# A change to a kernel

A Trainium2 kernel in Tile for eight cores. Each change is traced through the code before it is run; then its result is given, and at the end why.

## The inputs

From the reference program:

~~~python
kernel_name = 'mk_flamingo_gated_d1_seqx_r4_ed549a'
~~~

The reference program's inputs, by name, type and shape, before any split over the cores:

~~~text
x: bfloat16 [4, 512, 256]
ctx_1024: bfloat16 [4, 512, 256]
g_xattn: bfloat16 [1]
g_ffn: bfloat16 [1]
L0_ffn_gate_w: bfloat16 [16, 256]
L0_ffn_up_w: bfloat16 [16, 1024, 256]
L0_ffn_up_b: bfloat16 [16, 1024]
L0_ffn_gw: bfloat16 [16, 1024, 256]
L0_ffn_gb: bfloat16 [16, 1024]
L0_ffn_down_w: bfloat16 [16, 256, 1024]
L0_ffn_down_b: bfloat16 [16, 256]
L0_ffn_sh_gate_w: bfloat16 [512, 256]
L0_ffn_sh_up_w: bfloat16 [512, 256]
L0_ffn_sh_down_w: bfloat16 [256, 512]
~~~

## The kernel

This version passes the check below. Parts that the changes do not touch are left out, as marked.

~~~python
import numpy as np
import ml_dtypes
from contextlib import ExitStack
import concourse.bass as bass
import concourse.tile as tile
from concourse import mybir
F32 = mybir.dt.float32
BF = mybir.dt.bfloat16
I32 = mybir.dt.int32
F16 = mybir.dt.float16
Alu = mybir.AluOpType
Act = mybir.ActivationFunctionType
BIG = 1.0e30
W = 16
SH = (24, 18, 12, 6, 0)
HP = 20
NT = 287
HR = 144
RS = 34
DS = 33
CM = 64
CH = [(0, 32), (32, 96), (96, 160), (160, 224), (224, 288)]
def input_shard_spec():
    b = ("core_a", "core_b")
    e = ("core_a", "core_b", "hbm")
    s = {"x": (b, None, None), "ctx_1024": (b, None, None)}
    for n in ("up_w", "gw", "down_w"):
        s["L0_ffn_" + n] = (e, None, None)
    for n in ("up_b", "gb", "down_b"):
        s["L0_ffn_" + n] = (e, None)
    return s
def apx(t, off, dims, p0=0, np_=None):
    a = t[:]
    ps = a.ap[0][0]
    n = a.ap[0][1] if np_ is None else np_
    return bass.AP(a.tensor, a.offset + p0 * ps + off, [[ps, n]] + dims)
def kernel(tc, ins, outs):
    nc = tc.nc
    with ExitStack() as es:
        body(tc, nc, ins, outs, es)
def body(tc, nc, ins, outs, es):
    def pool(name, bufs=1, **k):
        return es.enter_context(tc.tile_pool(name=name, bufs=bufs, **k))
    PS = bass.MemoryType.PSUM
    cst = pool("cst")
    wtp = pool("wtp")
    dram = pool("dram", space=bass.MemoryType.DRAM)
    V, S, G, T, SP = nc.vector, nc.scalar, nc.gpsimd, nc.tensor, nc.sync
    x, ctx = ins["x"], ins["ctx_1024"]
    big_cm = tc.tile_pool(name="big", bufs=1)
    pre_cm = tc.tile_pool(name="pre", bufs=1)
    big, pre = big_cm.__enter__(), pre_cm.__enter__()
    Ct = cst.tile([128, 4, 256], BF, name="Ct")
    Xt = pre.tile([128, 4, 256], BF, name="Xt")
    identb = cst.tile([128, 128], BF, name="identb")
    gb = cst.tile([128, 2], BF, name="gxb")
    tg = cst.tile([128, 2], F32, name="tg")
    eps = cst.tile([128, 1], F32, name="eps")
    junk = cst.tile([128, 1], F32, name="junk")
    onef = pre.tile([128, 128], F32, name="onef")
    oneh = pre.tile([128, 512], BF, name="oneh")
    R = big.tile([64, NT + 1, RS], F32, name="R")
    mm = big.tile([128, 17, 2, HR], F16, name="mm")
    P = big.tile([128, 18, 1 + HR], F16, name="P")
    E = big.tile([64, 32], I32, name="E")
    M = [big.tile([64, DS], F32, name="M%d" % i) for i in range(2)]
    Db = [pre.tile([64, CM, DS], F32, name="Db%d" % i) for i in range(3)]
    padt = pre.tile([64, 512], F32, name="padt")
    DD = dram.tile([2, 288 + 64, 512], F32, name="DD")
    dd = DD[:]
    s6 = pre.tile([128, 4, 6], F32, name="s6")
    m2 = pre.tile([128, 4, 2], F32, name="m2")
    psum_ = pre.tile([128, 4, 128], F32, name="psum_")
    sqj = pre.tile([128, 256], BF, name="sqj")
    sqs = pre.tile([128, 4], F32, name="sqs")
    qn = pre.tile([128, 2, 4, 3], F32, name="qn")
    ve = pre.tile([128, 4], F32, name="ve")
    rv = pre.tile([128, 4], F32, name="rv")
    sb = pre.tile([128, 4], F32, name="sb")
    pc = pre.tile([128, 2, 3, 4, 3], BF, name="pc")
    er = pre.tile([128, 2, 2, 4, 3], F32, name="er")
    aug = pre.tile([128, 2, 4, 3, 6], BF, name="aug")
    dg = pre.tile([128, 4, 128], F32, name="dg")
    xT = pre.tile([128, 2, 512], BF, name="xT")
    cT = pre.tile([128, 2, 512], BF, name="cT")
    cTr = pre.tile([128, 2, 512], BF, name="cTr")
    xA = pre.tile([18, 512], BF, name="xA")
    cA = pre.tile([18, 512], BF, name="cA")
    cAr = pre.tile([18, 512], BF, name="cAr")
    sB = pre.tile([128, 512], F32, name="sB")
    sB0 = pre.tile([64, 512], F32, name="sB0")
    rows = [pre.tile([128, 512], F32, name="rows%d" % i) for i in range(2)]
    Draw = [pre.tile([64, CM, W], F32, name="Draw%d" % i) for i in range(3)]
    idf = pre.tile([128, 128], F32, name="idf")
    mtp_cm = tc.tile_pool(name="mtp", bufs=1)
    mtp = mtp_cm.__enter__()
    psd_cm = tc.tile_pool(name="psd", bufs=2, space=PS)
    pst_cm = tc.tile_pool(name="pst", bufs=1, space=PS)
    psd, pst = psd_cm.__enter__(), pst_cm.__enter__()
    def mms(p, ck, d, ks):
        r0, r1 = CH[ck]
        n = r1 - r0
        h = 32 if ck == 0 else 64
        for k in ks:
            np_ = 128 if k < 2 else 18
            base = k * 512 if k < 2 else 0
            tA = ((cT, cTr)[d] if k < 2 else (cA, cAr)[d])
            tB = xT if k < 2 else xA
            r = apx(tB, base + (511 if d else 0), [[-1 if d else 1, 512]], 0, np_)
            T.matmul(out=p[h * d:h * d + n], lhsT=apx(tA, base + r0, [[1, n]], 0, np_), rhs=r, start=(k == 0), stop=(k == 2))
    def dout(ck, d, eng):
        r0, r1 = CH[ck]
        n = r1 - r0
        h = 32 if ck == 0 else 64
        dst = bass.AP(dd.tensor, dd.offset + (d * 352 + r0) * 512, [[512, n], [2 * 512 + W, 32], [1, W]])
        eng.dma_start(out=dst, in_=rows[ck % 2][h * d:h * d + n, :].rearrange("p (l j) -> p l j", j=W))
    def din(ck, d, eng):
        r0, r1 = CH[ck]
        n = r1 - r0
        src = bass.AP(dd.tensor, dd.offset + (d * 352 + r0) * 512, [[W, 32], [512, n], [1, W]])
        eng.dma_start(out=Draw[ck % 3][32 * d:32 * d + 32, 0:n, :], in_=src)
    def dcalc(ck):
        p = psd.tile([128, 512], F32, name="pd")
        for d in range(2):
            mms(p, ck, d, range(3))
        o = rows[ck % 2]
        S.activation(out=o[:], in_=p[:], func=Act.Relu, scale=-1.0)
        G.tensor_tensor(out=o[:], in0=o[:], in1=sB[:], op=Alu.mult)
    def dchunk(ck, calc=True):
        if calc:
            dcalc(ck)
        for f in (dout, din):
            for d in range(2):
                f(ck, d, SP)
    def dsqrt(ck):
        r0, r1 = CH[ck]
        n = r1 - r0
        dr, db = Draw[ck % 3], Db[ck % 3]
        for q in range(2):
            S.activation(out=apx(db, q * (DS + 1) + 1, [[2 * DS, n // 2], [2, W]]), in_=apx(dr, q * W, [[2 * W, n // 2], [1, W]]),
                         func=Act.Sqrt)
    def put(E, i, k, n, p, rep):
        o = apx(aug, i * 72 + k, [[6, 12], [1, n]])
        s_ = apx(pc, (i * 3 + p) * 12, [[1, 12], [0 if rep else 12, n]])
        E.tensor_copy(out=o, in_=s_)
    ET = mybir.EngineType
    man = ExitStack()
    man.enter_context(tc.manual_schedule(engines={ET.PE, ET.Activation, ET.SP, ET.DVE}))
    manp = ExitStack()
    manp.enter_context(tc.manual_schedule(engines={ET.Pool}))
    if True:
        SP.dma_start(out=Xt[:], in_=x[0].rearrange("(c p) d -> p c d", p=128))
        S.dma_start(out=identb[:], in_=nc.inline_tensor(np.eye(128).astype(ml_dtypes.bfloat16), name="identb")[:, :])
        S.dma_start(out=Ct[:], in_=ctx[0].rearrange("(c p) d -> p c d", p=128))
        V.memset(eps[:], 1e-5)
        V.memset(oneh[:], 1.0)
        V.memset(onef[:], 1.0)
        S.activation(out=junk[:], in_=eps[:], func=Act.Sqrt)
        G.memset(padt[:], BIG)
        G.memset(R[:, 1:, 0:1], BIG)
# ... lines 161 to 164 left out
        for i, n in enumerate(("g_xattn", "g_ffn")):
            g = ins[n]
            SP.dma_start(out=gb[:, i:i + 1], in_=bass.AP(g[:].tensor, g[:].offset, [[0, 128], [1, 1]]))
        pw = pst.tile([128, 512], F32, name="pw")
        def warm(n):
            for _ in range(n):
                T.matmul(out=pw[:], lhsT=oneh[:, 0:128], rhs=oneh[:], start=True, stop=True)
        ptr = {}
        def transp(i, src):
            for k in range(2):
                ptr[i, k] = p = pst.tile([128, 512], BF, name="ptr%d%d" % (i, k))
                for c in range(4):
                    T.transpose(p[:, c * 128:(c + 1) * 128], src[:, c, k * 128:(k + 1) * 128], identb[:])
# ... lines 178 to 183 left out
        V.tensor_scalar(out=ve[:], in0=m2[:, :, 1], scalar1=1e-5, scalar2=None, op0=Alu.add)
        G.memset(qn[:, 1, :, 2], 1.0)
        for c in range(4):
            if c < 2:
                G.tensor_tensor(out=psum_[:, 2 * c:2 * c + 2, :], in0=Ct[:, 2 * c:2 * c + 2, 0:128], in1=Ct[:, 2 * c:2 * c + 2, 128:256], op=Alu.add)
        S.copy(out=xT[:, 0, :], in_=ptr[0, 0][:])
        S.activation(out=sqj[:], in_=Ct[:, 0, :], func=Act.Square, accum_out=sqs[:, 0:1])
        S.activation(out=qn[:, 0, :, 1], in_=m2[:, :, 1], func=Act.Sqrt, bias=eps[:])
        for c in range(1, 4):
            S.activation(out=sqj[:], in_=Ct[:, c, :], func=Act.Square, accum_out=sqs[:, c:c + 1])
        V.tensor_scalar(out=qn[:, 0, :, 0], in0=m2[:, :, 0], scalar1=-1.0, scalar2=None, op0=Alu.mult)
        V.reciprocal(out=rv[:], in_=ve[:])
        V.tensor_copy(out=xT[:, 1, :], in_=ptr[0, 1][:])
        warm(2)
        transp(1, Ct)
        V.tensor_scalar(out=qn[:, 0, :, 1], in0=qn[:, 0, :, 1], scalar1=-0.5, scalar2=None, op0=Alu.mult)
        V.scalar_tensor_tensor(out=rv[:], in0=rv[:], scalar=256.0, in1=m2[:, :, 1], op0=Alu.mult, op1=Alu.mult)
        V.reciprocal(out=sb[:], in_=qn[:, 0, :, 1])
        V.tensor_tensor(out=qn[:, 0, :, 2], in0=qn[:, 0, :, 1], in1=rv[:], op=Alu.mult)
        V.tensor_reduce(out=qn[:, 1, :, 0], in_=psum_[:], axis=mybir.AxisListType.X, op=Alu.add)
        V.tensor_copy(out=pc[:, 0, 0], in_=qn[:, 0])
        G.tensor_tensor(out=dg[:], in0=apx(idf, 0, [[0, 4], [1, 128]]), in1=apx(sb, 0, [[1, 4], [0, 128]]), op=Alu.mult)
        V.tensor_copy(out=qn[:, 1, :, 1], in_=sqs[:])
        V.tensor_tensor(out=er[:, 0, 0], in0=qn[:, 0], in1=pc[:, 0, 0], op=Alu.subtract)
        V.tensor_copy(out=pc[:, 1, 0], in_=qn[:, 1])
        V.tensor_copy(out=pc[:, 0, 1], in_=er[:, 0, 0])
        V.tensor_tensor(out=er[:, 1, 0], in0=qn[:, 1], in1=pc[:, 1, 0], op=Alu.subtract)
        V.tensor_tensor(out=er[:, 0, 1], in0=er[:, 0, 0], in1=pc[:, 0, 1], op=Alu.subtract)
        V.tensor_copy(out=pc[:, 1, 1], in_=er[:, 1, 0])
        V.tensor_copy(out=pc[:, 0, 2], in_=er[:, 0, 1])
        V.tensor_tensor(out=er[:, 1, 1], in0=er[:, 1, 0], in1=pc[:, 1, 1], op=Alu.subtract)
        put(V, 1, 5, 1, 0, False)
        put(V, 1, 3, 2, 0, False)
        V.tensor_copy(out=pc[:, 1, 2], in_=er[:, 1, 1])
# ... lines 218 to 223 left out
        p0 = [psd.tile([128, 512], F32, name="pd") for d in range(2)]
        warm(2)
        mms(p0[0], 0, 0, (0,))
        psb = pst.tile([128, 512], F32, name="psb")
        T.matmul(out=psb[:], lhsT=onef[:], rhs=dg[:].rearrange("p c n -> p (c n)"), start=True, stop=True)
        S.copy(out=sB0[0:32], in_=psb[0:32])
        S.copy(out=sB0[32:64], in_=apx(psb, 511, [[-1, 512]], 32, 32))
        pa = [pst.tile([128, 512], BF, name="ptr0%d" % i)[0:18] for i in range(2)]
# ... lines 232 to 234 left out
        V.tensor_copy(out=xA[:], in_=pa[0])
        V.tensor_copy(out=cA[:], in_=pa[1])
        V.tensor_copy(out=apx(cAr, 511, [[-1, 512]]), in_=pa[1])
        mms(p0[0], 0, 0, (1,))
        mms(p0[1], 0, 1, (0, 1))
        for d in range(2):
            mms(p0[d], 0, d, (2,))
            V.scalar_tensor_tensor(out=rows[0][32 * d:32 * d + 32], in0=p0[d][32 * d:32 * d + 32], scalar=0.0, in1=sB0[32 * d:32 * d + 32],
                                   op0=Alu.min, op1=Alu.mult)
            dout(0, d, (SP, S)[d])
        S.mul(out=sB[0:64], in_=psb[0:64], mul=-1.0)
        S.mul(out=sB[64:128], in_=apx(psb, 511, [[-1, 512]], 64, 64), mul=-1.0)
# ... lines 247 to 263 left out
        G.memset(Db[2][32:33, :, 0:1], BIG)
        G.memset(mm[64:128, :, :, NT - HR:HR], 0.0)
        dsqrt(1)
        dchunk(2)
    pst_cm.__exit__(None, None, None)
    raw_cm = tc.tile_pool(name="raw", bufs=2)
    psw_cm = tc.tile_pool(name="psw", bufs=2, space=PS)
    raw, psw = raw_cm.__enter__(), psw_cm.__enter__()
    wts, wload = weights(nc, ins, wtp, raw, psw, identb)
    Dkr = {t: Db[ck % 3][:, t - r0, :] for ck, (r0, r1) in enumerate(CH) for t in range(r0, r1)}
    shm = [0] + list(range(31))
    rvm = [31 - i for i in range(32)]
    def scan_y(t):
        V.tensor_tensor_scan(out=R[:, t + 1, 1:34], data0=M[(t // 2) % 2][:], data1=Dkr[t], initial=BIG, op0=Alu.min, op1=Alu.add)
    def scan_z(t):
        V.tensor_tensor_scan(out=R[:, t + 1, 1:34], data0=R[:, t, 0:33], data1=Dkr[t], initial=BIG, op0=Alu.min, op1=Alu.add)
    def pairmin(t):
        V.tensor_tensor(out=apx(M[(t // 2) % 2], 1, [[2, W]]), in0=apx(R, t * RS + 1, [[2, W]]),
                        in1=apx(R, t * RS + 3, [[2, W]]), op=Alu.min)
    def choices(t0, t1):
        n = t1 - t0
        up = apx(R, t0 * RS + 3, [[2, 16], [RS, n]])
        dg = apx(R, t0 * RS + 1, [[2, 16], [RS, n]])
        lf = apx(R, (t0 + 1) * RS + 1, [[2, 16], [RS, n]])
        g = t0 // HR
        mL, mD = (mm[64 * g:64 * g + 64, g:g + 16, k, t0 - HR * g:t1 - HR * g] for k in range(2))
        if t1 == NT:
            tm = [mtp.tile([64, 16, n], F32, name="cmin%d" % i) for i in range(2)]
            V.tensor_tensor(out=tm[0][:], in0=dg, in1=up, op=Alu.min)
            V.tensor_tensor(out=tm[1][:], in0=lf, in1=up, op=Alu.min)
            V.tensor_tensor(out=mL, in0=lf, in1=tm[0][:], op=Alu.is_lt)
            V.tensor_tensor(out=mD, in0=dg, in1=tm[1][:], op=Alu.is_le)
        else:
            f = [mtp.tile([64, 16, 48], F32, name="cf%d" % i, bufs=1) for i in range(3)]
            h = [mtp.tile([64, 16, 48], F16, name="ch%d" % i, bufs=2) for i in range(3)]
            f = [v[:, :, 0:n] for v in f]
            h = [v[:, :, 0:n] for v in h]
            G.tensor_tensor(out=f[1], in0=dg, in1=lf, op=Alu.subtract)
            G.tensor_tensor(out=f[2], in0=up, in1=lf, op=Alu.subtract)
            G.tensor_tensor(out=f[0], in0=dg, in1=up, op=Alu.subtract)
            for i in (1, 2, 0):
                S.activation(out=h[i], in_=f[i], func=Act.Sign)
                S.activation(out=h[i], in_=h[i], func=Act.Relu)
            G.tensor_tensor(out=mL, in0=h[1], in1=h[2], op=Alu.mult)
            G.tensor_tensor(out=h[0], in0=h[0], in1=h[1], op=Alu.add)
            S.activation(out=mD, in_=h[0], func=Act.Relu, scale=-1.0, bias=1.0)
    ends = [48, 96, 144, 192, 232, 254, 270, NT]
    K = None
    pairmin(0)
    scan_y(0)
    t0 = 0
    for t in range(0, NT - 1, 2):
        scan_z(t + 1)
        V.stream_shuffle(out=M[(t // 2 + 1) % 2][:, 0:1], in_=R[:, t + 1, 33:34], mask=shm)
        pairmin(t + 2)
        if t + 3 < NT:
            V.stream_shuffle(out=R[:, t + 3, 0:1], in_=R[:, t + 2, 33:34], mask=shm)
        scan_y(t + 2)
        if t + 2 in (36, 72):
# ... lines 323 to 327 left out
        if t + 2 == 40:
            K = consts(nc, cst, ins, tg)
        if t + 2 == CH[0][1]:
            dsqrt(2)
        if t + 2 in range(54, 190, 12):
            next(wload, None)
        if t + 2 == 150:
            for g in range(2):
                S.copy(out=P[64 * g:64 * g + 64, g, :], in_=K["row"][64 * g:64 * g + 64, :])
            G.memset(P[0:64, 1:18, 0:1], 0.0)
            G.memset(E[:], 0)
        if t + 2 == 232:
            S.activation(out=tg[:], in_=gb[:], func=Act.Tanh)
            S.activation(out=junk[:], in_=eps[:], func=Act.Sqrt)
        if t + 2 in ends:
            choices(t0, t + 2)
            t0 = t + 2
    choices(ends[-2], NT)
    x1 = cst.tile([128, 2, 256], F32, name="x1")
    for cm in (psw_cm, raw_cm, psd_cm, mtp_cm, pre_cm):
        cm.__exit__(None, None, None)
    with ExitStack() as es2:
        def pool2(name, bufs=1, **k):
            return es2.enter_context(tc.tile_pool(name=name, bufs=bufs, **k))
        backtrack(tc, nc, ins, pool2, K, R, mm, Ct, x1, shm, rvm, P, E)
    big_cm.__exit__(None, None, None)
    moe(tc, nc, ins, outs, pool, K, x1, wts, identb, man, manp)
def const(nc, pool, name, arr, dtype=F32, eng=None):
    arr = np.ascontiguousarray(arr)
    t = pool.tile(list(arr.shape), dtype, name=name)
    (eng or nc.gpsimd).dma_start(out=t[:], in_=nc.inline_tensor(arr, name="k_" + name)[tuple(slice(None) for _ in arr.shape)])
    return t
def consts(nc, bt, ins, tg):
    N = NT
    SP, S, G = nc.sync, nc.scalar, nc.gpsimd
    f = np.float32
    K = {}
    def c(name, arr, dtype=F32):
        K[name] = const(nc, bt, name, arr, dtype, SP)
# ... lines 367 to 373 left out
    c("key", np.broadcast_to(key, (64, N + 1)).astype(np.float16), F16)
    kk = 2.0 * np.arange(1, 2 * HR + 1).reshape(2, 1, 1, HR) - np.array([0.0, 1.0]).reshape(1, 1, 2, 1)
    c("key2", np.broadcast_to(kk, (2, 64, 2, HR)).reshape(128, 2, HR).astype(np.float16), F16)
    rw = np.arange(-2, HR - 1)[None, :] + np.repeat([0, HR], 64)[:, None]
    c("row", rw.astype(np.float16), F16)
    so = np.zeros((64, 3), f)
# ... lines 380 to 391 left out
    K["hmask"] = bt.tile([32, 256], F16, name="hmask")
    SP.dma_start(out=K["hmask"][:], in_=hmd[bass.ds(half, 1), :, :].rearrange("o p q -> (o p) q"))
    K["Xo"] = bt.tile([128, 2, 256], BF, name="Xo")
    SP.dma_start(out=K["Xo"][:], in_=ins["x"][0, bass.ds(half * 256, 256), :].rearrange("(c p) d -> p c d", p=128))
    K["tg"] = tg
    identf = const(nc, bt, "identf", np.eye(128, dtype=f), eng=SP)
# ... lines 398 to 404 left out
    K["selA"] = bt.tile([80, 130], BF, name="selA")
# ... lines 406 to 413 left out
    for i in range(6):
        z = 0x4B000000 if i >= 3 else 0
        s_ = SH[i] if i < 5 else 0
        t_, n_ = k_ << s_, np.where(k_ > 0, (k_ << s_) - 1, 0) | 0x80000000
        tb[:, i] = np.stack([z ^ t_, z ^ n_] + [np.full(128, z)] * 3, 1)
# ... lines 419 to 424 left out
    inf = np.zeros((128, 2, 16, 5)); inf[..., 0] = np.arange(128)[:, None, None]; inf[..., 1] = np.arange(16)
    c("info", inf.astype(NB), BF)
    K["identf"] = identf
    K["ones"] = bt.tile([32, 128], F16, name="ones")
    nc.vector.memset(K["ones"][:], 1.0)
    K["junk"] = bt.tile([128, 1], F32, name="junk2")
    K["eps"] = bt.tile([128, 1], F32, name="eps2")
    nc.gpsimd.memset(K["eps"][:], 1e-5)
    K["st"] = bt.tile([128, 2, 6], F32, name="st2")
    K["mv"] = bt.tile([128, 2, 2], F32, name="mv2")
    K["rs"] = bt.tile([128, 2], F32, name="rs2")
    return K
def backtrack(tc, nc, ins, pool, K, R, mm, Ct, x1, shm, rvm, P, E):
    PS = bass.MemoryType.PSUM
    V, S, G, T, SP = nc.vector, nc.scalar, nc.gpsimd, nc.tensor, nc.sync
    bt = pool("bt")
    N = NT
    prio, cw1, cw2, so, codes, ic, hmask, Xo, ones = (K[k] for k in ("prio", "cw1", "cw2", "so", "codes", "ic", "hmask", "Xo", "ones"))
    gx = K["tg"][:, 0:1]
    X = mybir.AxisListType.X
    qq = [bt.tile([128, 2, HR], F16, name="qq%d" % i) for i in range(2)]
    Gt = bt.tile([64, 1 + N], I32, name="Gt")
    hl = bt.tile([64, 2], F32, name="hl")
    br = bt.tile([32, 18], F32, name="br")
    C = bt.tile([32, 36], F32, name="C")
    sq = [bt.tile([32, 32], F32, name="sq%d" % i) for i in range(2)]
    sqt = [bt.tile([32, 32], F32, name="sqt%d" % i) for i in range(2)]
    gm = bt.tile([32, 1], F32, name="gm")
    Wt = bt.tile([32, 36], F32, name="Wt")
    oh = bt.tile([32, 36], F32, name="oh")
    wm = bt.tile([32, 1], F32, name="wm")
    inj = bt.tile([64, 16], F32, name="inj")
    ib = bt.tile([32, 16], F32, name="ib")
    jk = bt.tile([32, 36], F32, name="jk")
    xc = bt.tile([32, 2], F32, name="xc")
    xs = bt.tile([32, 1], F32, name="xs")
    se = bt.tile([128, 3, 16], F32, name="se")
    sx = bt.tile([128, 1], F32, name="sx")
    cu = bt.tile([64, 16, 2, N], F16, name="cu")
    Mx = bt.tile([64, 16, 1 + N], F16, name="Mx")
    Dl = bt.tile([64, 16, 1 + N], F16, name="Dl")
    Ef = bt.tile([64, 32], I32, name="Ef")
    cur = bt.tile([64, 17], F32, name="cur")
    meet = []
    def m(fn, *a, **k):
        meet.append(lambda: fn(*a, **k))
    def allred(i, src, dst, op):
        m(V.tensor_reduce, out=sq[i][:, 0:1], in_=src, axis=X, op=op)
        m(V.transpose, out=sqt[i][:], in_=sq[i][:])
        m(V.tensor_reduce, out=sq[i][0:1, 1:2], in_=sqt[i][0:1, :], axis=X, op=op)
        m(V.stream_shuffle, out=dst, in_=sq[i][:, 1:2], mask=[0] * 32)
    rb = apx(br, 15, [[-1, 16]])
    m(V.stream_shuffle, out=br[:, 0:16], in_=apx(R, N * RS + 3, [[2, 16]], 32, 32), mask=rvm)
    m(V.stream_shuffle, out=br[:, 16:18], in_=apx(R, (N - 1) * RS + 33, [[-RS, 2]], 32, 32), mask=rvm)
    m(V.stream_shuffle, out=hl[:], in_=R[:, N - 1:N + 1, 33], mask=shm)
    m(V.memset, hl[0:1, :], BIG)
    m(V.tensor_tensor, out=C[:, 0:16], in0=apx(R, N * RS + 3, [[2, 16]], 0, 32), in1=rb, op=Alu.add)
    m(V.tensor_tensor, out=C[:, 16:32], in0=apx(R, N * RS + 1, [[2, 16]], 0, 32), in1=rb, op=Alu.add)
    m(V.tensor_tensor, out=C[:, 32:34], in0=hl[0:32, :], in1=br[:, 15:17], op=Alu.add)
    m(V.tensor_tensor, out=C[:, 34:36], in0=hl[0:32, :], in1=br[:, 16:18], op=Alu.add)
    m(V.memset, sq[0][:], BIG)
    m(V.memset, sq[1][:], 0.0)
    allred(0, C[:], gm[:], Alu.min)
    m(V.scalar_tensor_tensor, out=Wt[:], in0=C[:], scalar=gm[:], in1=prio[:], op0=Alu.is_equal, op1=Alu.mult)
    allred(1, Wt[:], wm[:], Alu.max)
    m(V.tensor_scalar, out=oh[:], in0=Wt[:], scalar1=wm[:], scalar2=None, op0=Alu.is_equal)
    m(V.tensor_scalar, out=inj[0:32, :], in0=oh[:, 0:16], scalar1=574.0, scalar2=None, op0=Alu.mult)
    m(V.scalar_tensor_tensor, out=jk[:], in0=oh[:], scalar=1.0, in1=cw1[:], op0=Alu.mult, op1=Alu.mult, accum_out=xc[:, 0:1])
    m(V.scalar_tensor_tensor, out=jk[:], in0=oh[:], scalar=1.0, in1=cw2[:], op0=Alu.mult, op1=Alu.mult, accum_out=xc[:, 1:2])
    m(V.tensor_tensor, out=ib[:], in0=apx(oh, 15, [[-1, 16]]), in1=apx(oh, 31, [[-1, 16]]), op=Alu.add)
    m(V.scalar_tensor_tensor, out=inj[0:32, 0:15], in0=oh[:, 17:32], scalar=574.0, in1=inj[0:32, 0:15], op0=Alu.mult, op1=Alu.add)
    m(V.stream_shuffle, out=xs[:], in_=xc[:, 0:1], mask=list(range(1, 32)) + [0])
    m(V.tensor_scalar, out=ib[:], in0=ib[:], scalar1=574.0, scalar2=None, op0=Alu.mult)
    m(V.tensor_tensor, out=ib[:, 15:16], in0=ib[:, 15:16], in1=xc[:, 1:2], op=Alu.add)
    m(V.tensor_tensor, out=inj[0:32, 15:16], in0=inj[0:32, 15:16], in1=xs[:], op=Alu.add)
    m(V.stream_shuffle, out=inj[32:64, :], in_=ib[:], mask=rvm)
    m(V.tensor_tensor, out=se[64:128], in0=apx(inj, 0, [[0, 3], [1, 16]]), in1=codes[:], op=Alu.is_equal)
    m(V.tensor_copy, out=Dl[:, 1:16, N], in_=inj[:, 0:15])
    m(V.memset, Dl[:, 0, N:N + 1], 0.0)
    LH = bt.tile([64, 2, 16], F32, name="LH")
    LB = bt.tile([32, 2, 16], F32, name="LB")
    idl = bt.tile([64, 16], F32, name="idl")
    LP = bt.tile([32, 2, 16], F16, name="LP")
    rh = bt.tile([32, 2, 16, 16], F16, name="rh")
    for j in range(12, -1, -4):
        for g in range(2):
            n = N - HR if g else HR
            G.tensor_tensor(out=cu[:, j:j + 4, :, HR * g:HR * g + n], in0=mm[64 * g:64 * g + 64, j + g:j + g + 4, :, 0:n],
                            in1=apx(K["key2"], 0, [[0, 4], [HR, 2], [1, n]], 64 * g, 64), op=Alu.mult)
    G.memset(Mx[:, :, 0:1], 0.0)
    for j in range(17):
        p0, p1 = (64 if j == 16 else 0), (64 if j == 0 else 128)
        q = qq[j % 2]
        def one():
            if meet:
                meet.pop(0)()
        one()
        V.tensor_tensor(out=q[p0:p1], in0=mm[p0:p1, j], in1=apx(P, j * (1 + HR) + 1, [[-1, 2], [1, HR]], p0, p1 - p0), op=Alu.mult)
        if j:
            V.tensor_copy(out=P[64:128, j + 1, 0:1], in_=P[0:64, j, HR:HR + 1])
        one()
        if j == 16:
            V.tensor_copy(out=Gt[:, 1:1 + HR], in_=P[0:64, 16, 1:1 + HR])
        V.tensor_tensor_scan(out=P[p0:p1, j + 1, 1:1 + HR], data0=q[p0:p1, 0, :], data1=q[p0:p1, 1, :], initial=P[p0:p1, j + 1, 0:1], op0=Alu.max, op1=Alu.max)
    V.scalar_tensor_tensor(out=se[64:128], in0=se[64:128], scalar=1.0, in1=apx(P, 2 * (1 + HR) + N - HR - 2, [[1, 3], [1 + HR, 16]], 64, 64), op0=Alu.mult, op1=Alu.mult, accum_out=sx[64:128])
    V.tensor_copy(out=Gt[:, 1 + HR:1 + N], in_=P[64:128, 17, 1:1 + N - HR])
    V.tensor_copy(out=Gt[:, 0:1], in_=sx[64:128])
    for f_ in meet:
        f_()
    for ds_, eng, last, keep in (((0,), SP, 1, HP), ((1,), S, 1, HP), ((0, 1), T, HP + 1, 32)):
        e = [0, 0]
        for s in range(31, last - 1, -1):
            for d in ds_:
                q = 32 * d + s
                v = nc.values_load(Gt[q:q + 1, bass.ds(e[d], 1)], engines=[eng.engine], min_val=0, max_val=N,
                                   skip_runtime_bounds_check_because="the table holds rows 0..N by construction")
                if s <= keep:
                    eng.store(E[32 * d:32 * d + 1, s - 1:s], v)
                e[d] = v
    for j in range(15, -1, -1):
        V.tensor_tensor_scan(out=Mx[:, j, 1:1 + N], data0=cu[:, j, 0, :], data1=cu[:, j, 1, :], initial=0.0, op0=Alu.max, op1=Alu.max)
        (G if j > 2 else V).tensor_tensor(out=Dl[:, j, 0:N], in0=Mx[:, j, 1:1 + N], in1=Mx[:, j, 0:N], op=Alu.subtract)
    V.tensor_copy(out=idl[0:1, 0:1], in_=Dl[0:1, 3, 0:1])
    V.transpose(out=Ef[:], in_=E[:])
    V.scalar_tensor_tensor(out=cur[:, 16:17], in0=Ef[:, 0:1], scalar=2.0, in1=inj[:, 15:16], op0=Alu.mult, op1=Alu.add)
    psm = pool("psm", space=PS)
    dum = psm.tile([128, 384], F32, name="dum")
    def warm(n, t_=None):
        for i in range(n):
            if i == 0 and t_ is not None:
                T.matmul(out=dum[:, 0:288], lhsT=K["row"][0:64, 0:128], rhs=t_[:], start=True, stop=True)
            T.matmul(out=dum[:], lhsT=K["oneb"][:], rhs=K["blkb"][:, 0].rearrange("p a b -> p (a b)"), start=True, stop=True)
    for j in range(15, -1, -1):
        jk2 = bt.tile([64, 1 + N], F16, name="jk2" if j not in (15, 4) else "jk%d" % j)
# ... lines 559 to 562 left out
        jk3 = jk2
        V.scalar_tensor_tensor(out=jk2[:], in0=K["key"][:], scalar=cur[:, j + 1:j + 2], in1=Dl[:, j, :], op0=Alu.is_le, op1=Alu.mult, accum_out=cur[:, j:j + 1])
    V.tensor_scalar(out=idl[:], in0=cur[:, 1:17], scalar1=0.5, scalar2=so[:, 2:3], op0=Alu.is_lt, op1=Alu.mult)
    V.tensor_scalar(out=LH[:], in0=apx(cur, 0, [[1, 2], [1, 16]]), scalar1=so[:, 0:1], scalar2=so[:, 1:2], op0=Alu.mult, op1=Alu.add)
    V.tensor_tensor(out=LH[:, 0, :], in0=LH[:, 0, :], in1=idl[:], op=Alu.add)
    V.stream_shuffle(out=LB[:], in_=apx(LH, 15, [[16, 2], [-1, 16]], 32, 32), mask=rvm)
    V.tensor_tensor(out=LP[:, 0, :], in0=LH[0:32, 0, :], in1=LB[:, 1, :], op=Alu.min)
    V.tensor_tensor(out=LP[:, 1, :], in0=LH[0:32, 1, :], in1=LB[:, 0, :], op=Alu.max)
    V.tensor_tensor(out=rh[:], in0=apx(LP, 0, [[16, 2], [0, 16], [1, 16]]), in1=apx(hmask, 0, [[0, 2], [1, 256]]), op=Alu.mult)
    pb = psm.tile([128, 2, 256], F32, name="pb")
    T.matmul(out=pb[:], lhsT=ones[:], rhs=rh[:].rearrange("p a q j -> p (a q j)"), start=True, stop=True)
    warm(4)
    lim = bt.tile([128, 2, 256], F16, name="lim")
    S.copy(out=lim[:, 0, :], in_=pb[:, 0, :])
    S.copy(out=lim[:, 1, :], in_=pb[:, 1, :])
    ge = bt.tile([128, 4, 2, 256], BF, name="ge")
    p = [psm.tile([128, 256], F32, name="pe%d" % k) for k in range(2)]
    def lo_(c):
        V.tensor_scalar(out=ge[:, c, 0, :], in0=lim[:, 0, :], scalar1=ic[:, c:c + 1], scalar2=None, op0=Alu.is_le)
    for c in range(4):
        if c == 0:
            lo_(0)
            lo_(1)
        elif c > 1:
            lo_(c)
        V.tensor_scalar(out=ge[:, c, 1, :], in0=lim[:, 1, :], scalar1=ic[:, c:c + 1], scalar2=-1.0, op0=Alu.is_lt, op1=Alu.mult)
        for a_ in range(2):
            for k in range(2):
                T.matmul(out=p[k][:], lhsT=ge[:, c, a_, 128 * k:128 * k + 128], rhs=Ct[:, c, :], start=(c == 0 and a_ == 0), stop=(c == 3 and a_ == 1))
    warm(11)
    st, mv, rs = K["st"], K["mv"], K["rs"]
    def x1_(k):
        V.scalar_tensor_tensor(out=x1[:, k, :], in0=p[k][:], scalar=gx, in1=Xo[:, k, :], op0=Alu.mult, op1=Alu.add)
    def bn_(k):
        V.bn_stats(out=st[:, k, :], in_=x1[:, k, :])
    def ag_(k):
        V.bn_aggr(out=mv[:, k, :], in_=st[:, k, :])
    def ve_(k):
        S.activation(out=rs[:, k:k + 1], in_=mv[:, k, 1:2], func=Act.Sqrt, bias=K["eps"][:])
    for f_, k in ((x1_, 0), (x1_, 1), (bn_, 0), (bn_, 1), (ag_, 0), (ag_, 1), (ve_, 0), (ve_, 1)):
        f_(k)
    S.activation(out=K["junk"][:], in_=K["eps"][:], func=Act.Sigmoid)
    for k in range(2):
        V.reciprocal(out=rs[:, k:k + 1], in_=rs[:, k:k + 1])
NB = ml_dtypes.bfloat16
def weights(nc, ins, wtp, raw, psw, identb):
    S, T, Q = nc.scalar, nc.tensor, nc.sync
    w = {}
    w["up"] = wtp.tile([128, 2, 2, 1024], BF, name="upT")
    w["g"] = wtp.tile([128, 2, 2, 1024], BF, name="gT")
    w["dn"] = wtp.tile([128, 2, 8, 256], BF, name="dnT")
    w["sg"] = wtp.tile([128, 2, 512], BF, name="sgT")
    w["su"] = wtp.tile([128, 2, 512], BF, name="suT")
    w["sd"] = wtp.tile([128, 4, 256], BF, name="sdT")
    w["gate"] = wtp.tile([128, 2, 80], F32, name="gateT")
    w["b"] = wtp.tile([128, 2, 2, 8], F32, name="biasf")
    w["db"] = wtp.tile([128, 2, 256], BF, name="dnb")
    bb = wtp.tile([128, 2, 2, 8], BF, name="biasb")
    def load():
        def tr(dst, src, n):
            p = psw.tile([128, 1024], BF, name="pw")
            for i, b in enumerate(src):
                T.transpose(p[:, 128 * i:128 * i + 128], b, identb[:])
            S.copy(out=dst, in_=p[:, 0:128 * n])
        def rawt():
            return raw.tile([128, 2, 8, 256], BF, name="raw")
        ru, rg = rawt(), rawt()
        Q.dma_start(out=ru[:], in_=ins["L0_ffn_up_w"][:, :, :].rearrange("e (c p) d -> p e c d", p=128))
        Q.dma_start(out=rg[:], in_=ins["L0_ffn_gw"][:, :, :].rearrange("e (c p) d -> p e c d", p=128))
        with nc.allow_non_contiguous_dma("per-feature biases"):
            Q.dma_start(out=bb[:, 0], in_=ins["L0_ffn_up_b"][:, :].rearrange("e (c p) -> p e c", p=128))
            Q.dma_start(out=bb[:, 1], in_=ins["L0_ffn_gb"][:, :].rearrange("e (c p) -> p e c", p=128))
        db = ins["L0_ffn_down_b"][:, :]
        Q.dma_start(out=w["db"][:], in_=bass.AP(db.tensor, db.offset, [[0, 128], [256, 2], [1, 256]]))
        rga = raw.tile([16, 256], BF, name="rga", bufs=1)
        Q.dma_start(out=rga[:], in_=ins["L0_ffn_gate_w"][:, :])
        yield
        for key, r in (("up", ru), ("g", rg)):
            for e in range(2):
                for k in range(2):
                    tr(w[key][:, e, k, :], [r[:, e, c, 128 * k:128 * k + 128] for c in range(8)], 8)
                if e == 0:
                    yield
            if key == "up":
                rd = rawt()[:].rearrange("p e (k c) f -> p e k (c f)", k=2)
                Q.dma_start(out=rd, in_=ins["L0_ffn_down_w"][:, :, :].rearrange("e (k p) f -> p e k f", p=128))
            else:
                rsh = rawt()[:].rearrange("p e (a c) f -> p (e a) c f", a=2)
                for i, name in enumerate(("L0_ffn_sh_gate_w", "L0_ffn_sh_up_w")):
                    Q.dma_start(out=rsh[:, i], in_=ins[name][:, :].rearrange("(c p) d -> p c d", p=128))
                rsd = rsh[:, 2].rearrange("p (k c) f -> p k (c f)", k=2)
                Q.dma_start(out=rsd, in_=ins["L0_ffn_sh_down_w"][:, :].rearrange("(k p) f -> p k f", p=128))
            yield
        for e in range(2):
# ... lines 657 to 664 left out
        p = psw.tile([128, 1024], BF, name="pw")
# ... lines 666 to 670 left out
        S.copy(out=w["b"][:], in_=bb[:])
    return w, load()
def moe(tc, nc, ins, outs, pool, K, x1, w, identb, man, manp):
    from concourse.kernels.custom_comms.mesh import tile_mesh_allgather_device, tile_mesh_alltoall_device
    PS = bass.MemoryType.PSUM
    V, S, G, T, SP = nc.vector, nc.scalar, nc.gpsimd, nc.tensor, nc.sync
    grp = [list(range(8))]
    mo = pool("mo")
    identf, selA, blkb, tabs, c23, trib, oneb, io256, io2k, info = (K[k] for k in ("identf", "selA", "blkb", "tabs", "c23", "trib", "oneb", "io256", "io2k", "info"))
    gf = K["tg"][:, 1:2]
    mv, rs = K["mv"], K["rs"]
    hf = mo.tile([128, 2, 256], F32, name="hf")
    hb = mo.tile([128, 2, 256], BF, name="hb")
    for c in range(2):
        V.tensor_scalar(out=hf[:, c, :], in0=x1[:, c, :], scalar1=mv[:, c, 0:1], scalar2=rs[:, c:c + 1], op0=Alu.subtract, op1=Alu.mult)
    hall = mo.tile([128, 16, 256], BF, name="hall")
    sall = mo.tile([80, 8, 256], BF, name="sall")
    hT = mo.tile([128, 2, 256], F32, name="hT")
    hTb = mo.tile([128, 2, 256], BF, name="hTb")
    so = mo.tile([80, 256], F32, name="so")
    s1 = mo.tile([80, 256], F32, name="s1")
    F = mo.tile([80, 256], BF, name="F")
    psh_cm = tc.tile_pool(name="psh", bufs=1, space=PS)
    psh = psh_cm.__enter__()
    if True:
        p = [psh.tile([128, 256], F32, name="pht%d" % k) for k in range(2)]
# ... lines 697 to 699 left out
        V.tensor_copy(out=hT[:, 0], in_=p[0][:])
        S.copy(out=hT[:, 1], in_=p[1][:])
        for k in range(2):
            V.tensor_copy(out=hTb[:, k], in_=hT[:, k])
        V.tensor_copy(out=hb[:], in_=hf[:])
        q = psh.tile([80, 256], F32, name="plg")
        for k in range(2):
            T.matmul(out=q[:], lhsT=w["gate"][:, k, :], rhs=hT[:, k, :], start=(k == 0), stop=(k == 1))
        S.activation(out=so[:], in_=q[:], func=Act.Sigmoid)
        top = [t_[:].bitcast(BF).rearrange("p (f two) -> p f two", two=2)[:, :, 1] for t_ in (so, s1)]
        V.tensor_tensor(out=s1[:], in0=so[:], in1=top[0], op=Alu.subtract)
        S.copy(out=F[0:32], in_=top[0][0:32])
        V.tensor_tensor(out=F[64:80], in0=s1[64:80], in1=top[1][64:80], op=Alu.subtract)
        S.copy(out=F[32:64], in_=top[1][32:64])
# ... lines 714 to 717 left out
    th = mo.tile([128, 5], I32, name="th")
    nx = mo.tile([128, 5], I32, name="nx")
    cD = mo.tile([128, 1], F32, name="cD")
    cA = mo.tile([128, 1], F32, name="cA")
    ind = mo.tile([128, 3], BF, name="ind")
    o5 = mo.tile([1, 3], BF, name="o5")
    jkA = mo.tile([128, 1024], BF, name="jkA")
    scT = mo.tile([128, 2, 16], F32, name="scT")
    sel = mo.tile([128, 2, 16], BF, name="sel")
    ex = mo.tile([128, 2, 16], BF, name="ex")
    slot = mo.tile([128, 2, 16], F32, name="slot")
    zz = mo.tile([128, 16], F32, name="zz")
    rsd = mo.tile([128, 2, 16], F32, name="rsd")
    shh = mo.tile([128, 4, 256], BF, name="shh")
    su = mo.tile([128, 4, 256], BF, name="su")
    sg = mo.tile([128, 4, 256], BF, name="sg")
    ga = [mo.tile([128, 2, 256], F32, name="ga%d" % i) for i in range(2)]
    G.memset(o5[:], 1.0)
    V.tensor_copy(out=th[:], in_=tabs[:, 0])
# ... lines 737 to 739 left out
    ptB_cm = tc.tile_pool(name="ptB", bufs=1, space=PS)
    ptB = ptB_cm.__enter__()
    pB = [ptB.tile([128, 1024], F32, name="pB%d" % i) for i in range(2)]
    def fill(n, dum):
        for _ in range(n):
            T.matmul(out=dum, lhsT=oneb[:], rhs=blkb[:, 0].rearrange("p a b -> p (a b)"), start=True, stop=True)
    with tc.tile_pool(name="pss", bufs=2, space=PS) as pss:
        for c2 in range(2):
            pg = pss.tile([128, 2, 256], F32, name="psg")
            pu = pss.tile([128, 2, 256], F32, name="psu")
# ... lines 750 to 754 left out
            a = ga[c2]
            S.activation(out=a[:], in_=pg[:], func=Act.Sigmoid)
            S.copy(out=su[:, 2 * c2:2 * c2 + 2, :], in_=pu[:])
            V.tensor_tensor(out=sg[:, 2 * c2:2 * c2 + 2, :], in0=pg[:], in1=a[:], op=Alu.mult)
        fill(5, pB[1][:, 0:384])
    sv = sall[:].rearrange("p r t -> p (r t)")
    with tc.tile_pool(name="pst2", bufs=1, space=PS) as pt:
        for c in (0, 2, 1, 3):
            T.matmul(out=pB[c // 2][:, 512 * (c % 2):512 * (c % 2) + 512], lhsT=selA[:, 0:128], rhs=sv[:, 512 * c:512 * c + 512], start=True, stop=True)
        ptk = pt.tile([128, 16, 2], F32, name="ptk")
        for c in range(16):
            T.matmul(out=ptk[:, c, :], lhsT=sv[:, 128 * c:128 * c + 128], rhs=selA[:, 128:130], start=True, stop=True)
        dum = pt.tile([128, 384], F32, name="dum")
        fill(5, dum[:])
        pos = {}
        def upd(i):
            V.scalar_tensor_tensor(out=th[:, 3:5], in0=pos[i][:].bitcast(I32), scalar=SH[i] if i < 2 else 0, in1=nx[:, 3:5], op0=Alu.logical_shift_left, op1=Alu.bitwise_xor)
        for i in range(5):
            jkD = mo.tile([128, 1024], BF, name="jkD", bufs=2)
            V.tensor_scalar(out=jkD[:], in0=pB[0][:], scalar1=th[:, 0:1].bitcast(F32), scalar2=256.0, op0=Alu.is_ge, op1=Alu.add, accum_out=cD[:])
            S.activation(out=jkA[:], in_=pB[1][:], func=Act.Sign, bias=th[:, 1:2].bitcast(F32), accum_out=cA[:])
            if i:
                upd(i - 1)
            V.tensor_tensor(out=nx[:, 3:5], in0=th[:, 3:5], in1=tabs[:, i + 1, 3:5], op=Alu.bitwise_xor)
            if i < 4:
                V.tensor_tensor(out=nx[:, 0:3], in0=apx(th, 2, [[0, 3]]), in1=tabs[:, i + 1, 0:3], op=Alu.bitwise_xor)
            V.scalar_tensor_tensor(out=ind[:], in0=apx(cA, 0, [[0, 3]]), scalar=-0.5, in1=apx(cD, 0, [[0, 3]]), op0=Alu.mult, op1=Alu.is_le)
            if i == 0:
                V.tensor_copy(out=scT[:], in_=ptk[:].rearrange("p c e -> p e c"))
# ... lines 784 to 789 left out
            if i == 3:
                V.tensor_copy(out=info[:, :, :, 4], in_=rsd[:])
            wv = max(0, i - 1) % 3 if i in (2, 3) else 0
            pn = pt.tile([128, 3], F32, name="pn")
            po = pt.tile([128, 2], F32, name="po")
# ... lines 795 to 801 left out
            fill(7, dum[:])
            sh = SH[i] if i < 2 else 0
            if i < 4:
                V.scalar_tensor_tensor(out=th[:, 0:3], in0=pn[:].bitcast(I32), scalar=sh, in1=nx[:, 0:3], op0=Alu.logical_shift_left, op1=Alu.bitwise_xor)
            pos[i] = po
        upd(4)
        V.tensor_tensor(out=sel[:], in0=scT[:], in1=apx(th, 3, [[1, 2], [0, 16]]).bitcast(F32), op=Alu.is_ge)
        for e in range(2):
            V.tensor_tensor_scan(out=ex[:, e, 1:16], data0=sel[:, e, 0:15], data1=zz[:, 0:15], initial=0.0, op0=Alu.add, op1=Alu.add)
        psl = pt.tile([128, 2, 16], F32, name="ptk")
        T.matmul(out=psl[:], lhsT=trib[:], rhs=sel[:], start=True, stop=False)
        T.matmul(out=psl[:], lhsT=oneb[:], rhs=ex[:], start=False, stop=True)
        V.tensor_copy(out=slot[:], in_=psl[:])
        S.activation(out=cA[:], in_=cD[:], func=Act.Silu)
    ptB_cm.__exit__(None, None, None)
    Sm = mo.tile([128, 16, 2, 256], BF, name="Sm")
    xg = mo.tile([128, 2, 512], BF, name="xg")
    tk = mo.tile([128, 4, 5], F32, name="tk")
    tid = mo.tile([128, 4], F32, name="tid")
    scs = mo.tile([128, 4], F32, name="scs")
    ST = mo.tile([128, 4, 2048], BF, name="ST")
    hc = mo.tile([128, 2, 8, 256], BF, name="hc")
    eo = mo.tile([128, 4, 256], BF, name="eo")
    dbs = mo.tile([128, 4, 256], F32, name="dbs")
    gb = [mo.tile([128, 256], F32, name="gb%d" % i) for i in range(2)]
    pg2_cm, psf_cm = tc.tile_pool(name="psg2", bufs=1, space=PS), tc.tile_pool(name="psf", bufs=2, space=PS)
    pg2, psf = pg2_cm.__enter__(), psf_cm.__enter__()
    if True:
        pk = [pg2.tile([128, 512], F32, name="pxg%d" % k) for k in range(2)]
# ... lines 831 to 835 left out
        V.tensor_tensor(out=shh[:], in0=sg[:], in1=su[:], op=Alu.mult)
        for e in range(2):
            for k in range(2):
                (S.copy if k == 0 else V.tensor_copy)(out=xg[:, k, 256 * e:256 * e + 256], in_=pk[k][:, 256 * e:256 * e + 256])
        man.close()
        def upgate(e):
            for c in range(8):
                pg = psf.tile([128, 256], F32, name="pfg")
                pu = psf.tile([128, 256], F32, name="pfu")
                for k in range(2):
                    T.matmul(out=pg[:], lhsT=w["g"][:, e, k, 128 * c:128 * c + 128], rhs=xg[:, k, 256 * e:256 * e + 256], start=(k == 0), stop=(k == 1))
                for k in range(2):
                    T.matmul(out=pu[:], lhsT=w["up"][:, e, k, 128 * c:128 * c + 128], rhs=xg[:, k, 256 * e:256 * e + 256], start=(k == 0), stop=(k == 1))
                a = gb[c % 2]
                S.activation(out=a[:], in_=pg[:], func=Act.Silu, bias=w["b"][:, 1, e, c:c + 1])
                V.scalar_tensor_tensor(out=hc[:, e, c, :], in0=pu[:], scalar=w["b"][:, 0, e, c:c + 1], in1=a[:], op0=Alu.add, op1=Alu.mult)
        def down(e):
            for hh in range(2):
                po = psf.tile([128, 256], F32, name="pfo")
                for c in range(8):
                    T.matmul(out=po[:], lhsT=hc[:, e, c, 128 * hh:128 * hh + 128], rhs=w["dn"][:, e, c, :], start=(c == 0), stop=(c == 7))
                gq = 2 * e + hh
                V.scalar_tensor_tensor(out=eo[:, gq, :], in0=po[:], scalar=scs[:, gq:gq + 1], in1=dbs[:, gq, :], op0=Alu.mult, op1=Alu.add)
        upgate(0)
        p = pg2.tile([128, 4, 128], F32, name="pxg0")
# ... lines 861 to 864 left out
        V.tensor_copy(out=tk[:], in_=p[:, :, 0:5])
        V.scalar_tensor_tensor(out=tid[:], in0=tk[:, :, 1], scalar=128.0, in1=tk[:, :, 0], op0=Alu.mult, op1=Alu.add)
        V.tensor_tensor(out=scs[:], in0=tk[:, :, 4], in1=tk[:, :, 3], op=Alu.add)
        V.tensor_tensor(out=scs[:], in0=scs[:], in1=tk[:, :, 2], op=Alu.add)
        for gq in range(4):
            S.activation(out=dbs[:, gq, :], in_=w["db"][:, gq // 2, :], func=Act.Copy, scale=scs[:, gq:gq + 1])
        upgate(1)
        for gq in range(4):
# ... lines 873 to 876 left out
    part = [mo.tile([128, 8, b - a], BF, name="part%d" % i) for i, (c, a, b) in enumerate(pcs)]
    rcv = [mo.tile([128, 8, b - a], BF, name="rcv%d" % i) for i, (c, a, b) in enumerate(pcs)]
    fin = [mo.tile([128, 8, 256], BF, name="fin%d" % c) for c in range(2)]
    fo = [mo.tile([128, b - a], BF, name="fo%d" % i) for i, (c, a, b) in enumerate(pcs)]
    of = outs[0][:, :, :].flatten().rearrange("(r c p d) -> c p r d", r=8, c=2, p=128)
    with tc.manual_schedule(engines={mybir.EngineType.PE}):
        pz = []
        for i, (c, a, b) in enumerate(pcs):
            pz.append((pg2, pg2, psf)[i].tile([128, b - a], F32, name=("pxg0", "pxg1", "pfo")[i]))
# ... lines 886 to 888 left out
        for i, (c, a, b) in enumerate(pcs):
            m = 512 // (b - a)
            for r in range(0, 8, m):
                p = psf.tile([128, m, b - a], F32, name=("pfg", "pfu")[n_ev % 2])
                for u in range(m):
                    for gq in range(4):
                        T.matmul(out=p[:, u, :], lhsT=ST[:, gq, 256 * (r + u) + 128 * c:256 * (r + u) + 128 * c + 128], rhs=eo[:, gq, a:b], start=(gq == 0), stop=(gq == 3))
                (S.copy if n_ev % 2 == 0 else V.tensor_copy)(out=part[i][:, r:r + m, :], in_=p[:])
                n_ev += 1
            tile_mesh_alltoall_device(tc, rcv[i][:], part[i][:], replica_groups=grp, stream=i)
# ... lines 899 to 909 left out
~~~

## The check

Each version is built for the chip and then run in the instruction-level simulator with its race detector on. The run must end, and the outputs must be finite and agree with the reference within bounds. A version can fail by a data race, a semaphore race, a deadlock, NaN or inf, wrong values, a read of memory that it has not written, or a refusal by the build. The simulator fills memory that was never written with NaN and refuses most reads of bytes that still belong to an earlier tile. Tile gives a tile its slot at its first write; tiles of one tag take their slots in the order in which the code first writes them, while other ready work may be reordered; a deadlock over slots is found when the kernel is built.

## Change 1, to the kernel above

~~~diff
--- before.py
+++ after.py
@@ -133,12 +133,12 @@
             for d in range(2):
                 f(ck, d, SP)
     def dsqrt(ck):
-        r0, r1 = CH[ck]
-        n = r1 - r0
+        n = CH[ck][1] - CH[ck][0]
         dr, db = Draw[ck % 3], Db[ck % 3]
-        for q in range(2):
-            S.activation(out=apx(db, q * (DS + 1) + 1, [[2 * DS, n // 2], [2, W]]), in_=apx(dr, q * W, [[2 * W, n // 2], [1, W]]),
-                         func=Act.Sqrt)
+        for a, b in ((0, 8), (8, n)) if ck == 0 else ((0, n),):
+            for q in range(2):
+                S.activation(out=apx(db, (a + q) * DS + q + 1, [[2 * DS, (b - a) // 2], [2, W]]), in_=apx(dr, (a + q) * W, [[2 * W, (b - a) // 2], [1, W]]),
+                             func=Act.Sqrt)
     def put(E, i, k, n, p, rep):
         o = apx(aug, i * 72 + k, [[6, 12], [1, n]])
         s_ = apx(pc, (i * 3 + p) * 12, [[1, 12], [0 if rep else 12, n]])
@@ -288,11 +288,11 @@
         g = t0 // HR
         mL, mD = (mm[64 * g:64 * g + 64, g:g + 16, k, t0 - HR * g:t1 - HR * g] for k in range(2))
         if t1 == NT:
-            tm = [mtp.tile([64, 16, n], F32, name="cmin%d" % i) for i in range(2)]
-            V.tensor_tensor(out=tm[0][:], in0=dg, in1=up, op=Alu.min)
-            V.tensor_tensor(out=tm[1][:], in0=lf, in1=up, op=Alu.min)
-            V.tensor_tensor(out=mL, in0=lf, in1=tm[0][:], op=Alu.is_lt)
-            V.tensor_tensor(out=mD, in0=dg, in1=tm[1][:], op=Alu.is_le)
+            tm = [big.tile([64, 16, n], F32, name="cmin%d" % i) for i in range(2)]
+            return [lambda: V.tensor_tensor(out=tm[0][:], in0=dg, in1=up, op=Alu.min),
+                    lambda: V.tensor_tensor(out=tm[1][:], in0=lf, in1=up, op=Alu.min),
+                    lambda: V.tensor_tensor(out=mL, in0=lf, in1=tm[0][:], op=Alu.is_lt),
+                    lambda: V.tensor_tensor(out=mD, in0=dg, in1=tm[1][:], op=Alu.is_le)]
         else:
             f = [mtp.tile([64, 16, 48], F32, name="cf%d" % i, bufs=1) for i in range(3)]
             h = [mtp.tile([64, 16, 48], F16, name="ch%d" % i, bufs=2) for i in range(3)]
@@ -342,14 +342,14 @@
         if t + 2 in ends:
             choices(t0, t + 2)
             t0 = t + 2
-    choices(ends[-2], NT)
+    lastc = choices(ends[-2], NT)
     x1 = cst.tile([128, 2, 256], F32, name="x1")
     for cm in (psw_cm, raw_cm, psd_cm, mtp_cm, pre_cm):
         cm.__exit__(None, None, None)
     with ExitStack() as es2:
         def pool2(name, bufs=1, **k):
             return es2.enter_context(tc.tile_pool(name=name, bufs=bufs, **k))
-        backtrack(tc, nc, ins, pool2, K, R, mm, Ct, x1, shm, rvm, P, E)
+        backtrack(tc, nc, ins, pool2, K, R, mm, Ct, x1, shm, rvm, P, E, lastc)
     big_cm.__exit__(None, None, None)
     moe(tc, nc, ins, outs, pool, K, x1, wts, identb, man, manp)
 def const(nc, pool, name, arr, dtype=F32, eng=None):
@@ -434,7 +434,7 @@
     K["mv"] = bt.tile([128, 2, 2], F32, name="mv2")
     K["rs"] = bt.tile([128, 2], F32, name="rs2")
     return K
-def backtrack(tc, nc, ins, pool, K, R, mm, Ct, x1, shm, rvm, P, E):
+def backtrack(tc, nc, ins, pool, K, R, mm, Ct, x1, shm, rvm, P, E, lastc):
     PS = bass.MemoryType.PSUM
     V, S, G, T, SP = nc.vector, nc.scalar, nc.gpsimd, nc.tensor, nc.sync
     bt = pool("bt")
@@ -518,14 +518,22 @@
         def one():
             if meet:
                 meet.pop(0)()
-        one()
+        if j:
+            one()
+        else:
+            lastc[0]()
         V.tensor_tensor(out=q[p0:p1], in0=mm[p0:p1, j], in1=apx(P, j * (1 + HR) + 1, [[-1, 2], [1, HR]], p0, p1 - p0), op=Alu.mult)
         if j:
             V.tensor_copy(out=P[64:128, j + 1, 0:1], in_=P[0:64, j, HR:HR + 1])
         one()
+        if j == 0:
+            lastc[1]()
         if j == 16:
             V.tensor_copy(out=Gt[:, 1:1 + HR], in_=P[0:64, 16, 1:1 + HR])
         V.tensor_tensor_scan(out=P[p0:p1, j + 1, 1:1 + HR], data0=q[p0:p1, 0, :], data1=q[p0:p1, 1, :], initial=P[p0:p1, j + 1, 0:1], op0=Alu.max, op1=Alu.max)
+        if j == 0:
+            lastc[2]()
+            lastc[3]()
     V.scalar_tensor_tensor(out=se[64:128], in0=se[64:128], scalar=1.0, in1=apx(P, 2 * (1 + HR) + N - HR - 2, [[1, 3], [1 + HR, 16]], 64, 64), op0=Alu.mult, op1=Alu.mult, accum_out=sx[64:128])
     V.tensor_copy(out=Gt[:, 1 + HR:1 + N], in_=P[64:128, 17, 1:1 + N - HR])
     V.tensor_copy(out=Gt[:, 0:1], in_=sx[64:128])
~~~

### Trace

1. The diff, hunk by hunk.
   - `dsqrt`: chunk 0 is split into rows (0, 8) and (8, n). It touches Draw, Db and Act.Sqrt.
   - `choices`, branch `t1 == NT`: `tm` moves from `mtp` to `big` (tags cmin0 and cmin1, [64, 16, 17] F32). The four V instructions become lambdas.
   - Call site: `lastc = choices(ends[-2], NT)` is passed to `backtrack`.
   - `backtrack` signature: gains `lastc`.
   - Row loop of `backtrack`: at j = 0 the first `one()` is replaced by `lastc[0]`. `lastc[1]` follows the second `one()`, and `lastc[2]` and `lastc[3]` follow the scan. They touch `mm`, R, the cmin tiles and the `meet` list.

2. `dsqrt` indices. The old output offset was `q * (DS + 1) + 1`; the new one is `(a + q) * DS + q + 1`.
   - At a = 0 the new form is q*33 + q + 1, which equals the old one.
   - For ck = 0, n = 32. The first piece has 4 row pairs starting at row 0, and the second has (32-8)/2 = 12 pairs starting at row 8.
   - q = 1 in the second piece starts at row 9, column 2, which is the row parity of the old code since 8 is even.
   - The input offset `(a + q) * W` with step 2W matches.
   - 4 + 12 = 16 pairs, the old count. For other chunks the loop has one trip with a = 0, b = n. Every element is written once with the same value.

3. Does a lambda capture something that changes later? `mL, mD = (... for k in range(2))` is unpacked at the call, so both are fixed access patterns. `up`, `dg`, `lf` and `tm` are locals of that one call. With t0 = 270, t1 = 287: n = 17 and g = 270 // 144 = 1. So `mL` and `mD` are mm[64:128, 1:17, k, 126:143]. The operands and partitions are those of the old instructions, so legality is unchanged.

4. The cmin tiles. Each is 16*17*4 = 1088 bytes per partition, 2176 together. They now live in `big`, which closes after `backtrack` returns, whereas `mtp` closes before it. The deferred use therefore has a live pool. `lastc[0]` writes tm[0] before `lastc[2]` reads it, and `lastc[1]` writes tm[1] before `lastc[3]` reads it. The growth is small.

5. Does dropping one `one()` leave a `meet` entry too late? `se` is read just after the row loop, before `for f_ in meet`. Counting the entries:
   - br, br, hl, hl memset: 4.
   - Four writes of C: 8. Two sq memsets: 10. First allred: 14.
   - Wt: 15. Second allred: 19. oh: 20. inj: 21. Two accumulations into xc: 23.
   - ib 24, inj 25, xs 26, ib 27, ib 28, inj 29, inj shuffle 30, se 31, Dl copy 32, Dl memset 33.

   The loop now offers 1 + 16*2 = 33 calls. Entry 31, the write of `se`, still runs inside the loop, at j = 15's second call: after trip j, 2j + 1 entries are done, so j = 15 gives 31. `se` is ready, and the list is empty exactly at the end.

6. Row loop reads of `mm`. At j = 0, `p0, p1 = 0, 64`, so `in0=mm[p0:p1, j]` covers partitions 0 to 63 only. That is disjoint from mm[64:128, 1:17]. At j = 1 the read is mm[0:128, 1], which includes columns 126 to 142 on partitions 64 to 127. `lastc[2]` and `lastc[3]` were traced at j = 0, so that read gets the new values. j = 16 reads partitions 64 to 127 of row 16, also after the writes. The V chain is sound.

7. Are there other readers of mm[64:128, 1:17, :, 126:143]? Yes, above the row loop:
   `for j in range(12, -1, -4):` with `G.tensor_tensor(out=cu[:, j:j + 4, :, HR * g:HR * g + n], in0=mm[64 * g:64 * g + 64, j + g:j + g + 4, :, 0:n], ...)`.
   For g = 1, n = 287 - 144 = 143.
   - First trip, j = 12: mm[64:128, 13:17, :, 0:143].
   - Middle, j = 4: mm[64:128, 5:9, :, 0:143].
   - Last, j = 0: mm[64:128, 1:5, :, 0:143].

   Together the four trips read rows 1 to 16 and columns 0 to 142, so all of 126 to 142. The reads stand in the code before `lastc[2]()` and `lastc[3]()`.

8. Which order holds between them? In the old code `choices(ends[-2], NT)` ran before `backtrack`, so the G multiplies were readers after the write and waited on it. In the new code the multiplies are recorded first and the V writes second. Dependencies follow the order of the code, so the pair becomes write-after-read: the V writes wait for the G reads. The race is closed, but the multiplies are bound to see the old contents.

9. Does the inverted wait make a cycle? The G multiplies need `mm` from the earlier `choices` calls, `key2`, and space for `cu`. None of these needs `lastc`. V at j = 0 waits for G and then continues. No loop of waits appears.

10. What are the old contents? The printed writers of `mm` are these.
    - `G.memset(mm[64:128, :, :, NT - HR:HR], 0.0)`, which is column 143 alone.
    - The earlier `choices` calls, ends 48 to 270. On partitions 64 to 127 these give columns 0 to 48, 48 to 88, 88 to 110 and 110 to 126.

    Columns 126 to 142 of rows 1 to 16 are first written by `lastc[2]` and `lastc[3]`. The memset covering only column 143 fits a design where `choices` fills the rest. Two left-out stretches of setup could hold another write, but nothing printed does. `mm` is the one tile of its tag in `big`, a pool opened before the others, so no earlier tile's data is implied there. The bytes hold the simulator's NaN fill.

11. What follows? `cu` for rows 270 to 286 is NaN * key2 = NaN, for all 16 columns j. `cu` then feeds the Mx scans, `Dl` and the accumulations into `cur`, which select the limits for the attention sums. Even with finite stale bytes, the choices of the last 17 anti-diagonals would be absent from `Mx`, so the path limits would be wrong. The backtracking table `Gt` is right, since it comes from the V chain of step 6.

12. Forecast. The split square root, the `meet` count, the cmin pool and the row loop hold. The certain fault is the early G multiply into `cu`, which reads mm[64:128, 1:17, :, 126:143] before its only printed writer on every schedule. It should first show as NaN on the way, out of that multiply. The same event could be reported as a read of unwritten memory, and wrong values come third.

Verdict before the run: it produces NaN or inf (chance of passing: 4 in 100).

### Result

The version read memory that it had not written, or went out of bounds.

~~~text
concourse.bass_interp.WorkerFailure: Worker process crashed during simulation: 1 (exit code 1), 2 (exit code 1), 3 (exit code 1), 4 (exit code 1), 5 (exit code 1), 6 (exit code 1), 7 (exit code 1), 8 (exit code 1)
Worker 1 raised RuntimeError: Attempt to read data for sbuf tensor mm_118 (id: 16) accessed memory that's partially uninitialized
(The other workers' errors are in this exception's `raised`, and on stderr.)
~~~

## Trying a fix

Steps 7, 8 and 10 found it. The partially uninitialized `mm_118` in worker 1's message fits the first `g = 1` multiply into `cu`: columns 0 to 125 written, 126 to 142 not. The multiplies must be recorded after `lastc[2]()` and `lastc[3]()`, the deferral kept.

~~~diff
--- before.py
+++ after.py
@@ -507,9 +507,4 @@
     LP = bt.tile([32, 2, 16], F16, name="LP")
     rh = bt.tile([32, 2, 16, 16], F16, name="rh")
-    for j in range(12, -1, -4):
-        for g in range(2):
-            n = N - HR if g else HR
-            G.tensor_tensor(out=cu[:, j:j + 4, :, HR * g:HR * g + n], in0=mm[64 * g:64 * g + 64, j + g:j + g + 4, :, 0:n],
-                            in1=apx(K["key2"], 0, [[0, 4], [HR, 2], [1, n]], 64 * g, 64), op=Alu.mult)
     G.memset(Mx[:, :, 0:1], 0.0)
     for j in range(17):
@@ -535,4 +530,9 @@
             lastc[2]()
             lastc[3]()
+            for i in range(12, -1, -4):
+                for g in range(2):
+                    n = N - HR if g else HR
+                    G.tensor_tensor(out=cu[:, i:i + 4, :, HR * g:HR * g + n], in0=mm[64 * g:64 * g + 64, i + g:i + g + 4, :, 0:n],
+                                    in1=apx(K["key2"], 0, [[0, 4], [HR, 2], [1, n]], 64 * g, 64), op=Alu.mult)
     V.scalar_tensor_tensor(out=se[64:128], in0=se[64:128], scalar=1.0, in1=apx(P, 2 * (1 + HR) + N - HR - 2, [[1, 3], [1 + HR, 16]], 64, 64), op0=Alu.mult, op1=Alu.mult, accum_out=sx[64:128])
     V.tensor_copy(out=Gt[:, 1 + HR:1 + N], in_=P[64:128, 17, 1:1 + N - HR])
~~~

The eight multiplies are now recorded after both writes of `mm`, so they wait for columns 126 to 142. The writes need no result of `cu`, and the first reader of `cu` stands after the row loop, so no cycle of waits arises. The `meet` count stays 33 and no tile grows. The remaining risk is a second fault hidden by the early crash, such as the late first writes of the `cmin` tiles in `big`; the build already accepted those. Chance of passing: 91 in 100.

The patched version passed the check.

The pass confirms that the reordered reads meet written bytes; it was not run on a chip. The patch cures the fault and keeps the deferral. "so they wait for columns 126 to 142" holds, by what they read, for four of the eight multiplies: the `g = 0` ones read partitions 0 to 63 and did not need moving. Three of those wait only because they stand behind a `g = 1` multiply in the Pool queue. The split in `dsqrt` was not tested alone.

## Why change 1 failed

Tile takes dependencies in the order of the code, so a read recorded ahead of a write waits only for earlier writes, and the write then waits for the read. The rule is Tile's handling of reads and writes; the passing order bears it out. Before the change, `choices(ends[-2], NT)` wrote `mL` and `mD` before `backtrack` began, which protected the multiplies.

A chip would be harmed too: the code lets `cu` take stale bytes for rows 270 to 286 (not run).

The trace in hindsight. The forecast found the right fault but not how it shows: NaN was predicted first, and the run reported the uninitialized read that step 12 ranked second.

Steps 7, 8 and 10 decided it.

Step 12 is false in "It should first show as NaN on the way": the simulator refused the read of `mm`, so the NaN that step 11 puts into `cu` never formed. Step 10 is false in "a pool opened before the others": `cst`, `wtp` and `dram` open before `big`. The `meet` recount of step 5 holds, and the patched version keeps it: 33 entries, 1 + 16*2 = 33 calls.

The doubt left by step 10, a write in left-out setup lines, is settled: the message shows bytes unwritten, and moving the reads behind the deferred writes was enough to pass.

To carry over. When writes are deferred into a later function, list every reader of the written region in code order, on other engines too, and check that each one that needs the new values still stands after the new place of the write.
